# A change to a kernel

A Trainium2 kernel in raw Bass. Each change is traced through the code before it is run; then its result is given, and at the end why.

## The inputs

From the reference program:

~~~python
kernel_name = 'mk_gnn_ffn_d2_gnn_r8_d787f3'
~~~

The reference program's inputs, by name, type and shape:

~~~text
x: float32 [6250, 256]
src: int32 [106250]
dst: int32 [106250]
edge_weight: float32 [106250]
L0_ffn_Wr: float32 [256, 8]
L0_ffn_br: float32 [8]
L0_ffn_ln_g: float32 [8, 256]
L0_ffn_ln_b: float32 [8, 256]
L0_ffn_W1: float32 [8, 256, 1024]
L0_ffn_b1: float32 [8, 1024]
L0_ffn_W2: float32 [8, 1024, 256]
L0_ffn_b2: float32 [8, 256]
L1_gnn_W1: float32 [256, 256]
L1_gnn_b1: float32 [256]
L1_gnn_W2: float32 [256, 256]
L1_gnn_b2: float32 [256]
L1_gnn_gamma: float32 [256]
L1_gnn_beta: float32 [256]
L1_ffn_attention_mask: float32 [8, 1, 1, 512]
L1_ffn_wr: float32 [256, 1]
L1_ffn_br: float32 [1]
L1_ffn_w1: float32 [256, 1024]
L1_ffn_b1: float32 [1024]
L1_ffn_w2: float32 [1024, 256]
L1_ffn_b2: float32 [256]
~~~

## The kernel

This version passes the check below. Parts that the changes do not touch are left out, as marked.

~~~python
# ... lines 1 to 3 stand in the diff
P = 128
ALU = mybir.AluOpType
ACT = mybir.ActivationFunctionType
F32 = mybir.dt.float32
BF16 = mybir.dt.bfloat16
I32 = mybir.dt.int32
I16 = mybir.dt.int16
AX = mybir.AxisListType
FAR = 1.0e6
# ... lines 13 to 16 left out
        self.engine, self.sem, self.n, self.loop, self.k = engine, sem, 0, None, 0
# ... lines 18 to 29 left out
        _, _, per = self.loop
# ... lines 31 to 33 left out
def gnn_program(nc, x, src, dst, edge_weight, Wr, br, ln_g, ln_b, W1, b1, W2, b2,
                gW1, gb1, gW2, gb2, gamma, beta, fwr, fbr, fw1, fb1, fw2, fb2, out):
    N, D = x.shape
    E = src.shape[0]
    NE, H = W1.shape[0], W1.shape[2]
    T = -(-N // P)
    LAST = N - (T - 1) * P
    KC = D // P
    HC = H // P
# ... lines 43 to 49 left out
    NIT = -(-NI // P)
# ... lines 51 to 55 left out
    EP = 125
# ... lines 57 to 70 left out
    CH = 7
    NCH = T // CH
    assert CH * NCH == T
    PP = 2 * P
    NT = 2 * ((2 * N - NE) // PP + NE)
    KSEL = max(1, N // 2) - 1
    NF = -(-KSEL // P)
    FLAST = KSEL - (NF - 1) * P
    FPAD = T * P + P
    with ExitStack() as ctx:
        def sb(name, shape, dt=F32):
            return ctx.enter_context(nc.sbuf_tensor(name, shape, dt))
        def sem(name):
            return ctx.enter_context(nc.semaphore(name))
        def dram(name, shape, dt=F32):
            return nc.dram_tensor(name, shape, dt).ap()
        raw = dram("edges_as_given", [NBLK, 3, P], I32)
        rec = dram("edge_blocks", [NBLK, 3, P], I32)
# ... lines 89 to 91 left out
        x2_t = dram("residual_rows", [FPAD, D])
# ... lines 93 to 97 left out
        reg_a = sb("reg_a", [P, NE * KC * H])
        reg_b = sb("reg_b", [P, NE * HC * D])
# ... lines 100 to 108 left out
        WRS = sb("wrs", [P, KC, NE])
# ... lines 110 to 112 left out
        etab = sb("etab", [1, NT + 4], I32)
        slot_t = sb("slot_t", [P, 3 * (NT + 2)])
        XACCf = reg_a[:, 0:T * (D + 1)]
        XACC = XACCf.rearrange("p (t d) -> p t d", d=D + 1)
        X = XACC[:, :, 0:D]
        W1B = [reg_a[:, k * KC * H:(k + 1) * KC * H].rearrange("p (c h) -> p c h", c=KC) for k in range(2)]
# ... lines 119 to 122 left out
        w2s = reg_b[:, :].rearrange("p (e c d) -> p e c d", e=NE, c=HC)
        w2ff = reg_b[:, :]
        recs = reg_b[:, T * D:T * D + NIT * 3 * P].bitcast(I32).rearrange("p (k a j) -> p k a j", k=NIT, a=3)
# ... lines 126 to 131 left out
        SRCI = tables[:, 2 * NIP:3 * NIP].bitcast(I32)
# ... lines 133 to 137 left out
        fw1s = tables[:, 0:KC * H].rearrange("p (c h) -> p c h", c=KC)
        fw2s = tables[:, KC * H:KC * H + HC * D].rearrange("p (c d) -> p c d", c=HC)
# ... lines 140 to 142 left out
        def carve(start, *sizes):
            views, at = [], start
            for n in sizes:
                views.append(work[:, at:at + n])
                at += n
            assert at <= WORK
            return views
        DSTR, SRCR, DSTF, HIB, CMPD, CMPS, PADM, PADR = carve(0, EC + 2, EC, EC + 2, EC, EC // 2, EC // 2, W, 3 * P)
        DSTR, SRCR, PADR = DSTR.bitcast(I32), SRCR.bitcast(I32), PADR.bitcast(I32)
# ... lines 152 to 156 left out
        assert T * (D + 1) + (OHR + 8) * P <= NE * KC * H and OHR % 4 == 0 and NI % 4 == 0
        G, BOH8 = carve(0, UM * W, 2 * 246)
# ... lines 159 to 162 left out
        BOH8 = [b_[:, 1:10, :] for b_ in BOHP]
# ... lines 164 to 173 left out
        assert 24 * P + NIT * P // 2 <= NE * KC * H - T * (D + 1) and 24 * P + 8 * T <= NE * KC * H - T * (D + 1)
# ... lines 175 to 178 left out
        BLKF, BLKT = reg_b[0:1, at:at + NIP], reg_b[0:1, at + NIP:at + 2 * NIP].bitcast(I32)
        assert at + 2 * NIP <= NE * HC * D
# ... lines 181 to 183 left out
        SROW = ta[:, 8 * P:8 * P + NIT * P].bitcast(I32).rearrange("p (k j) -> p k j", j=P)
        SROWF = ta[:, 0:NIT * P].rearrange("p (k j) -> p k j", j=P)
        BSRC = tables[:, 3 * NIP:4 * NIP].bitcast(I32)
# ... lines 187 to 191 left out
        assert T * D + 3 * QW <= NE * HC * D and QW <= NE * D
        XR, XT, ZB = carve(0, 2 * CH * D, 2 * D, 2 * D)
        XR = XR.rearrange("p (s t d) -> p s t d", s=2, d=D)
        XT = XT.rearrange("p (s c n) -> p s c n", s=2, c=KC)
        ZB = ZB.rearrange("p (s d) -> p s d", s=2)
        TE = T * NE
        LG, PR, EQ, OHB, TOT, INC, TI = carve(0, TE, TE, TE, 2 * TE, 2 * TE, 2 * TE, 4 * T)
        A_OH = work[:, 0:8 * P]
        at = 9 * TE + 4 * T
        B_OH, C_OH = work[:, at:at + 16 * NT], work[:, at + 16 * NT:at + 24 * NT]
        assert 8 * P <= 3 * TE and at + 24 * NT <= WORK
# ... lines 203 to 205 left out
        INV = dict(moe=0, ffn=2 * T)
        IDT = INC[:, TE:TE + T]
        GT = INC[:, TE + T:TE + 3 * T].rearrange("p (s t) -> p s t", s=2)
        PR3, EQ3, LG3 = (a_.rearrange("p (t e) -> p t e", e=NE) for a_ in (PR, EQ, LG))
        OH1, OH2 = (OHB[:, k * TE:(k + 1) * TE].rearrange("p (t e) -> p t e", e=NE) for k in range(2))
# ... lines 211 to 221 stand in the diff
        GB2X = tb[:, (KC + 7) * D:(KC + 8) * D + 1]
        GW2X = tb[:, (KC + 8) * D + 1:(KC + 8) * D + 1 + KC * (D + 1)].rearrange("p (c d) -> p c d", c=KC)
        assert T * (D + 1) + (KC + 8) * D + 1 + KC * (D + 1) <= NE * HC * D
        FBR = BRB[:, NE:NE + 1]
        gate_t, gidx_t, sidx_t = (slot_t[:, k * (NT + 2):(k + 1) * (NT + 2)] for k in range(3))
        gidx_t, sidx_t = gidx_t.bitcast(I32), sidx_t.bitcast(I32)
# ... lines 228 to 232 left out
        PIDX = sm(32).bitcast(I32)
        POS, JUNK = sm(8), sm(64)
        CNT = sm(104)
        FIXS = sm(52)
        START1, START2, BASE, DELTA = (sm(T + 1) for _ in range(4))
        SEL = sm(8 * (MIX1 - MIX0))
        J14 = sm(NIT)
        ZERO = sm(2 * NT)
# ... lines 241 to 244 left out
        EPSC, EPSC2, ZEROC, PCOL = sm(1), sm(1), sm(1), sm(1)
        VAR2, RS1 = sm(T), sm(T)
        SGN = sm(T - 1)
        J7 = sm(NIT)
        ST, STI, BLF, ENF, NB49, INCL, OFF, KK, DK, TJ = (sm(T + 1) for _ in range(10))
        BSEL, KSL, ATB, ATK, ATC = (sm(NIT) for _ in range(5))
        BLKI = sm(NIT).bitcast(I32)
# ... lines 252 to 262 stand in the diff
        DISORDER = sm(1).bitcast(I32)
        assert taken[0] <= SMALL, taken[0]
        ps = [ctx.enter_context(nc.psum_tensor(f"bank{k}", [P, 512], F32)) for k in range(8)]
        sems = {}
        def z(name):
            if name not in sems:
                sems[name] = ctx.enter_context(nc.semaphore(name))
            return sems[name]
        def nodes(a, c, n=CH):
            return a[c * CH * P:(c * CH + n) * P, :].rearrange("(t p) d -> p t d", p=P)
        def row1(a, n):
            return a.rearrange("(a n) -> a n", a=1).to_broadcast([P, n])
# ... lines 275 to 282 left out
        NORMS = dict(ln0=("a", 0), ln1=("a", 1), ln3=("a", 2), ln5=("a", 3), ln4=("b", 0))
        def norms(tag, what, c=0):
            which, before = NORMS[tag]
            return z(f"norm_{what}_{which}"), c + before * NCH
# ... lines 287 to 290 left out
        def rows_out(k, before, n=None):
            each = (NCH + 1 - k) // 2
            return z(f"rows_out{k}"), 16 * (before * each + (each if n is None else n))
# ... lines 294 to 330 left out
        assert NFT * P <= N
        SEARCH = [(28, 3), (25, 3), (22, 3), (19, 3), (16, 3), (13, 3), (10, 3), (7, 3), (4, 3), (1, 3), (0, 1)]
        MOE = dict(tag="moe", tiles=NT, tiles_before=0, bias=4 * NE, gelu=ACT.Gelu, table=xn2_t, target=x2_t)
        FFN = dict(tag="ffn", tiles=NFT, tiles_before=NT, bias=4 * NE + NE * HC, gelu=ACT.Gelu_apprx_tanh, table=xn4_t, target=out)
        TILES_BEFORE = dict(rt=0, c1=T, c2=2 * T)
        CONV = dict(p1=0, p2=1)
# ... lines 337 to 345 left out
        def per_node(a_, n=NE):
            return a_.rearrange("p (t o) -> p t o", o=1).to_broadcast([P, a_.shape[1], n])
        def per_column(a_, n):
            return a_.rearrange("p (o d) -> p o d", o=1).to_broadcast([P, n, a_.shape[1]])
# ... lines 350 to 363 left out
        def _(sp):
# ... lines 365 to 370 left out
            for c in range(NCH):
                n = CH - (c == NCH - 1)
                sp.dma_start(X[:, c * CH:c * CH + n, :], nodes(x, c, n)).then_inc(z(f"x_in{c}"), 16)
            sp.dma_start(X[0:LAST, T - 1, :], x[(T - 1) * P:N, :]).then_inc(z(f"x_in{NCH - 1}"), 16)
            full = (NBLK - 1) * P
            for a, arr in enumerate((dst, src, edge_weight.bitcast(I32))):
# ... lines 377 to 415 left out
            for c in range(NCH + 3):
                if c < NCH:
                    sp.wait_ge(z("s_add"), NPR)
                    sp.dma_start(nodes(x2_t, c), X[:, c * CH:(c + 1) * CH, :]).then_inc(z("x1_out"), 16)
                if c >= 3:
                    sp.wait_ge(*norms("ln1", "norm", c - 2))
                    sp.dma_start(nodes(xn2_t, c - 3), ACC[:, (c - 3) * CH:(c - 2) * CH, 0:D]
                                 ).then_inc(z(f"rows_out{(c - 3) % 2}"), 16)
            sp.dma_start(x2_t[T * P:FPAD, :], X[:, 0, :]).then_inc(z("x1_out"), 16)
            sp.wait_ge(z("x1_out"), 16 * (NCH + 1))
            sp.wait_ge(*norms("ln1", "norm", NCH))
            sp.wait_ge(z("tile_mm"), T)
            for k in range(2):
                sp.wait_ge(*rows_out(k, 0))
            for e in range(NE):
                sp.dma_start(w2s[:, e, :, :], W2[e].rearrange("(c p) d -> p c d", p=P)).then_inc(z("w2_in"), 16)
            sp.wait_ge(z("experts_set"), 1)
            for j in range(NT // 2):
                e = expert(SP_, j)
                if j >= 2:
                    sp.wait_ge(z("net_mm1"), (j - 1) * HC)
                sp.dma_start(W1B[j % 2], W1[bass.ds(e, 1), :, :].rearrange("o (c p) h -> p (o c) h", p=P)
                             ).then_inc(z(f"w1_in{j % 2}"), 16)
            for k in range(2):
                sp.wait_ge(z(f"net_added{k}"), 16 * (NT // 2))
            for c in range(NCH):
                sp.dma_start(X[:, c * CH:(c + 1) * CH, :], nodes(x2_t, c)).then_inc(z(f"x_in{c}"), 16)
# ... lines 443 to 465 left out
            relays("p2")
# ... lines 467 to 469 left out
            for c in range(NCH):
# ... lines 471 to 474 left out
                sp.dma_start(nodes(out, c, n), X[:, c * CH:c * CH + n, :]).then_inc(z("sum_out"), 16)
            sp.dma_start(out[(T - 1) * P:N, :], X[0:LAST, T - 1, :]).then_inc(z("sum_out"), 16)
# ... lines 477 to 480 left out
            for k in range(2):
                sp.wait_ge(z(f"net_added{k}"), 16 * ((NT + NFT) // 2))
        @block.gpsimd
        def _(pool):
# ... lines 485 to 489 left out
            g.iota(PCOL, [[0, 1]], base=0, channel_multiplier=1, **ok).then_inc(z("const"), 1)
# ... lines 491 to 499 left out
            with pool.If(disorder(POOL_) > 0):
# ... lines 501 to 503 left out
                with pool.Fori(0, NBLK) as b_:
                    pool.dma_start(EDGE[:, :], raw[bass.ds(b_, 1), :, :].rearrange("b a j -> j (b a)"),
                                   allow_slow_non_contiguous=True).then_inc(z("fix_in"), 16)
                    pool.wait_ge(z("fix_idx"), b_ + 1)
# ... lines 508 to 515 left out
                    pool.wait_ge(z("fix_in"), b_ * 64 + 80)
# ... lines 517 to 532 left out
            def network(tag, tiles, tiles_before, table, target, **_):
                pairs, before = tiles // 2, tiles_before // 2
                def gather(j):
                    if j:
                        pool.wait_ge(z("net_tr"), j + before)
                    for h in range(2):
                        g.indirect_dma_start(GX[:, h, :], None, table,
                                             bass.IndirectOffsetOnAxis(ap=gidx_t[:, 2 * j + h:2 * j + h + 1], axis=0)
                                             ).then_inc(z(f"net_in{h}"), 16)
# ... lines 542 to 552 stand in the diff
                for j in range(pairs):
                    if j + 3 < pairs:
                        gather(j + 3)
                    scatter(j)
            def gathers(tag, table):
                for b_ in range(NBLK):
                    u = b_ % UC
                    if b_ >= UC and b_ % 4 == 0:
                        pool.wait_ge(z(f"{tag}_free"), b_ - UC + 4)
                    g.indirect_dma_start(GC[:, u, 0:D], None, table,
                                         bass.IndirectOffsetOnAxis(ap=BSRC[:, b_:b_ + 1], axis=0)
                                         ).then_inc(z(f"conv_in{u // 4}"), 16)
            pool.wait_ge(z("s_add"), NPR)
            pool.wait_ge(z("x1_out"), 16 * (NCH + 1))
            for k in range(2):
                pool.wait_ge(*rows_out(k, 0))
# ... lines 569 to 575 stand in the diff
            pool.wait_ge(z("bsrc_set"), 1)
            gathers("p1", conv1_t)
            for k in range(2):
                pool.wait_ge(*rows_out(k, 2))
            gathers("p2", conv2_t)
# ... lines 581 to 584 left out
        def _(act):
# ... lines 586 to 600 left out
            for c in range(NCH + 1):
                if c < NCH:
                    ln_std("ln0", c)
                if c >= 1:
                    ln_apply("ln0", c - 1, lambda i: X[:, (c - 1) * CH + i, :], lambda i: XN[:, (c - 1) * CH + i, :])
            act.wait_ge(z("edges_f"), 1)
            act.wait_ge(z("small_set"), 1)
            for b in range(B_ACT, T):
                astep(a.activation(CMPS[0:EP, :], HIS[0:EP, :], ACT.Sign, bias=SGN[0:EP, b - 1:b], scale=-1.0,
                                   accum_out=CNT[0:EP, 52 + b:53 + b]))
# ... lines 611 to 620 left out
            for q in range(EARLY, NQ):
                if by_act(q):
                    k, user = q // 2 % 2, hots_user(q)
                    act.wait_ge(z("s_rel"), q + 1)
                    for b_ in range(4):
                        ins = a.activation(DISTA[:, k, b_, :], IOTA[:], ACT.Abs, bias=relative(q)[:, b_:b_ + 1],
# ... lines 627 to 636 left out
            def scale_onehots(tag, tiles, steps):
                for n in range(steps):
                    t = n % T
                    act.wait_ge(z("inv_oh"), INV[tag] + n + 1)
                    a.activation(B_OH[:, n % 8, 0:tiles], C_OH[:, n % 8, 0:tiles], ACT.Copy, scale=IDT[:, t:t + 1]
                                 ).then_inc(z(f"{tag}_scaled"), 1)
            def network(tag, tiles, tiles_before, bias, gelu, **_):
                pairs, before = tiles // 2, tiles_before // 2
                act.wait_ge(z("slots"), 1 + (tag == "ffn"))
# ... lines 646 to 652 stand in the diff
                        a.activation(HT[j % 2][:, k, :], ps[1 + k // 2][:, k % 2 * PP:(k % 2 + 1) * PP], gelu,
                                     bias=PT[:, bass.ds(col, 1)]).then_inc(z("net_gelu"), 1)
            def evacuate(tag, t):
                act.wait_ge(z("tile_tr"), t + 1 + TILES_BEFORE[tag])
# ... lines 657 to 660 left out
            for c in range(NCH + 1):
                if c < NCH:
                    ln_std("ln1", c, 0, True)
                if c >= 1:
                    ln_apply("ln1", c - 1, lambda i: X[:, (c - 1) * CH + i, :], lambda i: ACC[:, (c - 1) * CH + i, 0:D], 0,
# ... lines 666 to 672 left out
            scale_onehots("moe", NT, 2 * T)
            network(**MOE)
            for c in range(NCH + 1):
                if c < NCH:
                    ln_std("ln3", c)
                if c >= 1:
                    if c >= 3:
                        act.wait_ge(*rows_out((c - 1) % 2, 1, (c - 1) // 2))
                    ln_apply("ln3", c - 1, lambda i: X[:, (c - 1) * CH + i, :], lambda i: XR[:, (c - 1) % 2, i, :])
# ... lines 682 to 699 left out
            inv_root("di", RM)
# ... lines 701 to 710 left out
            target_hots("p2")
# ... lines 712 to 717 left out
            def normed4(t):
                act.wait_ge(*norms("ln4", "scale", t // CH + 1))
                row = a.activation(ACC[:, t, 0:D], X[:, t, :], ACT.Identity, bias=NB[:, 1, t:t + 1], scale=RS[:, 1, t:t + 1])
                ins = a.activation(X[:, t, :], X[:, t, :], ACT.Identity, bias=NB[:, 1, t:t + 1], scale=RS1[:, t:t + 1])
# ... lines 722 to 742 left out
        def _(v):
# ... lines 744 to 758 left out
            def ln_scale(tag, c, s=0, extra=None, twice=False, plus_one=None):
                w_ = slice(c * CH, (c + 1) * CH)
# ... lines 761 to 773 left out
                v.scalar_tensor_tensor(n, MV[:, s, w_, 0], -1.0, r, ALU.mult, ALU.mult).then_inc(norms(tag, "scale")[0], 1)
# ... lines 775 to 806 left out
            for b in range(1, T):
                step(v.tensor_scalar(CMPD[0:EP, :], HID[0:EP, :], float(b), None, ALU.is_lt, ALU.add,
                                     accum_out=CNT[0:EP, b:b + 1]))
            step(v.scalar_tensor_tensor(CMPD[0:EP, :], DSTF[0:EP, 0:EC], 0.0, DSTF[0:EP, 1:EC + 1], ALU.add, ALU.is_gt,
                                        accum_out=CNT[0:EP, 50:51]))
            v.engine_nop().then_inc(z("counted"), 1)
            for b in range(1, B_ACT):
                step(v.tensor_scalar(CMPD[0:EP, :], HIS[0:EP, :], float(b), None, ALU.is_lt, ALU.add,
                                     accum_out=CNT[0:EP, 52 + b:53 + b]))
            v.engine_nop().then_inc(z("counted"), 1)
            def attributes(st, nblk, j_of, groups, pair):
# ... lines 818 to 840 left out
                for k in range(groups):
                    v.tensor_scalar(JUNK[:, 0:T - 1], OFF[:, 1:T], j_of[:, k:k + 1], None, ALU.is_le, ALU.add,
                                    accum_out=BSEL[:, k:k + 1])
# ... lines 844 to 846 left out
                w_ = slice(0, groups)
# ... lines 848 to 876 left out
            with v.If(disorder(DVE_) > 0):
                fix = Chain(v, z("fix_step"))
                with v.Fori(0, NBLK) as b_:
                    fix.enter(b_, 0, 12)
                    v.wait_ge(z("fix_in"), b_ * 64 + 32)
                    v.wait_ge(z("fix_rank"), b_ * 2 + 1)
# ... lines 883 to 886 left out
                    v.wait_ge(z("fix_rank"), b_ * 2 + 2)
                    fix(v.scalar_tensor_tensor(JUNK[:, 0:T], ps[5][:, 0:T], 1.0, BOH[:, 0:T], ALU.mult, ALU.mult,
                                                accum_out=EF[:, 1:2]))
# ... lines 890 to 894 left out
                    v.wait_ge(z("fix_count"), b_ + 1)
# ... lines 896 to 904 left out
            row_out(lambda o_, i_: v.tensor_scalar(o_, i_, float(D), None, ALU.mult).then_inc(z("row_used"), 1),
# ... lines 906 to 956 left out
            def in_columns(a_, n):
                return a_.rearrange("p (j o) -> p j o", o=1).to_broadcast([P, a_.shape[1], n])
# ... lines 959 to 996 left out
            def pair_tables():
# ... lines 998 to 1002 left out
                for k in range(0, NIT, 3):
                    w_ = min(3, NIT - k)
# ... lines 1005 to 1009 left out
                    if k == 3:
                        at = 8 * MIX0 - 3 * P
                        step(v.tensor_scalar(SEL, bank[:, at:at + 8 * (MIX1 - MIX0)], float(NBA), None, ALU.is_ge))
# ... lines 1013 to 1016 left out
                step(v.scalar_tensor_tensor(BLKF[:, 0:NI], BLKT[:, 0:NI], -float(UC), BLKF[:, 0:NI], ALU.mult, ALU.add))
                step(v.tensor_scalar(ROW_C, BLKF[:, 0:NI], float(D + 1), None, ALU.mult))
                step(v.tensor_scalar(ENDS[:, 0:P], IOTA[:], 4.0, 3.0, ALU.mult, ALU.add))
                step(v.tensor_scalar(ENDS[:, P:NB4], IOTA[:, 0:NB4 - P], 4.0, 4.0 * P + 3.0, ALU.mult, ALU.add))
                v.tensor_tensor(CMPB, in_columns(ATK[:, 0:NIT], NB4), per_column(ENDS, NIT), ALU.is_le
                                ).then_inc(z("pair_diag"), 1)
                yield True
# ... lines 1024 to 1026 left out
                for part, (st, nblk, q0) in enumerate(((START1, NBA, 0), (START2, NBB, QUADS[0]))):
                    groups, n = GROUPS[part], 2 * QUADS[part]
                    for _ in attributes(st, nblk, J14, groups, True):
                        yield False
                    if part:
                        step(v.tensor_scalar(ATK[:, 0:groups], ATK[:, 0:groups], float(BASE2 // P), None, ALU.add))
                    w_ = slice(2 * q0, 2 * q0 + n)
                    for attr, to, scale in ((ATB, ROW_SA[:, w_], float(D + 1)), (ATK, ROW_SB[:, w_], 1.0),
                                            (ATC, CSP[:, w_], 1.0)):
                        diagonal(attr[:, 0:groups])
                        yield True
# ... lines 1038 to 1041 left out
            def s_relative(q):
                v.wait_ge(*landings(q))
                v.tensor_tensor(relative(q).rearrange("p (k s) -> p k s", s=2),
                                QG[landing(q)][:, :, D + 1].rearrange("p (k s) -> p k s", s=2),
                                in_columns(CSP[:, 2 * q:2 * q + 2], 2), ALU.subtract).then_inc(z("s_rel"), 1)
            def s_onehots(q):
# ... lines 1048 to 1051 left out
                v.tensor_tensor(hots(q), per_column(IOTA[:], 4),
                                in_columns(relative(q), P), ALU.is_equal).then_inc(z("s_oh"), 1)
# ... lines 1054 to 1104 left out
            def invert(tag, tiles, steps, value):
                low, high = (HILO[:, k, :, :].rearrange("p s t -> p (s t)") for k in (1, 0))
                for n in range(0, steps, 4):
# ... lines 1108 to 1110 left out
                    v.tensor_tensor(C_OH[:, k:k + m, 0:tiles], per_column(IOTA[:, 0:tiles], m), in_columns(high[:, n:n + m], tiles),
                                    ALU.is_equal).then_inc(z("inv_oh"), m)
                    v.tensor_tensor(A_OH[:, k:k + m, :], per_column(IOTA[:], m), in_columns(low[:, n:n + m], P), ALU.is_equal)
                    v.wait_ge(z("inv_oh"), INV[tag] + n + m)
                    v.tensor_tensor(B_OH[:, k:k + m, tiles:2 * tiles], C_OH[:, k:k + m, 0:tiles], in_columns(value[:, n:n + m], tiles),
                                    ALU.mult).then_inc(z("inv_gate"), m)
                v.wait_ge(z(f"{tag}_inv"), steps + 1)
                r, free = A_OH.rearrange("p s n -> p (s n)")[:, 0:tiles], B_OH.rearrange("p s n -> p (s n)")[:, 0:tiles]
                step(v.tensor_scalar(r, ps[2][:, 0:tiles], 1.0, 0.0, ALU.subtract, ALU.max))
                step(v.tensor_copy(gidx_t[:, 0:tiles], r))
                step(v.tensor_scalar(free, ps[2][:, 0:tiles], 0.0, SC[:, 0:1], ALU.is_equal, ALU.mult))
                step(v.scalar_tensor_tensor(r, ps[2][:, 0:tiles], -1.0, free, ALU.add, ALU.add))
                step(v.tensor_copy(sidx_t[:, 0:tiles], r))
                step(v.tensor_copy(gate_t[:, 0:tiles], ps[2][:, tiles:2 * tiles]))
                v.engine_nop().then_inc(z("slots"), 1)
            def places(pos, n):
                step(v.tensor_copy(TII[:, 0, 0:n, :], pos[:, 0:n, :]))
                step(v.tensor_scalar(TII[:, 1, 0:n, :], TII[:, 0, 0:n, :], P - 1, None, ALU.bitwise_and))
                step(v.tensor_scalar(TII[:, 0, 0:n, :], TII[:, 0, 0:n, :], 7, None, ALU.arith_shift_right))
                step(v.tensor_copy(HILO[:, :, 0:n, :], TII[:, :, 0:n, :]))
            def network(tag, tiles, tiles_before, **_):
                pairs, before = tiles // 2, tiles_before // 2
                experts = tag == "moe"
                def normed(j, e):
                    v.wait_ge(z("net_tr"), j + 1 + before)
                    if j:
                        v.wait_ge(z("net_mm1"), (j + before) * HC)
                    if experts:
                        for c in range(KC):
                            ins = v.tensor_scalar(XE[:, c, :], ps[0][:, c * PP:(c + 1) * PP],
                                                  PT[:, bass.ds(e * KC + c, 1)],
                                                  PT[:, bass.ds(e * KC + (NE * KC + c), 1)], ALU.mult, ALU.add)
                    else:
# ... lines 1144 to 1160 stand in the diff
                        es[j] = expert(DVE_, j) if experts else None
                        normed(j, es[j])
                    if j >= 2:
                        result(j - 2, es.pop(j - 2))
            def score_parts():
                v.wait_ge(z("beta_in"), T)
                step(v.tensor_tensor(GFB, GAMB, FWRB, ALU.mult))
                yield
                for c in range(KC):
                    step(v.scalar_tensor_tensor(DUMP, GW2X[:, c, 0:D], 1.0, GFB, ALU.mult, ALU.mult,
                                                accum_out=GW2X[:, c, D:D + 1]))
                    yield
                step(v.scalar_tensor_tensor(DUMP, GB2X[:, 0:D], 1.0, GFB, ALU.mult, ALU.mult, accum_out=GB2X[:, D:D + 1]))
                v.engine_nop().then_inc(z("column_set"), 1)
                yield
                for total, row in ((MINUS_G, GFB), (MINUS_F, FWRB)):
                    step(v.tensor_reduce(total, row, AX.X, ALU.add))
                    step(v.tensor_scalar(total, total, -1.0, None, ALU.mult))
                    yield
# ... lines 1180 to 1185 stand in the diff
                    if i % 4 == 0:
                        offs = table_offsets(DVE_, ROW_D[:, i:i + 4], (T - 1) * (D + 1))
                    v.wait_ge(z(f"{tag}_mm"), i + 1)
                    if i:
                        v.wait_ge(z("conv_add"), CONV[tag] * NI + i)
                    acc = ACCf[:, bass.ds(offs[i % 4], D + 1)]
                    v.tensor_tensor(acc, acc, ps[i % 8][:, 0:D + 1], ALU.add).then_inc(z("conv_add"), 1)
                    if side is not None and i % 8 == 6:
                        next(side, None)
# ... lines 1195 to 1198 left out
            for c in range(NCH + 1):
                if c < NCH:
                    ln_stats("ln1", c, lambda i: X[:, c * CH + i, :])
# ... lines 1202 to 1221 left out
            step(v.tensor_tensor(LG3, l3, per_node(RS1), ALU.mult))
            step(v.tensor_tensor(LG3, LG3, per_column(BRB[:, 0:NE], T), ALU.add))
            step(v.tensor_reduce(RM, LG3, AX.X, ALU.max))
            step(v.tensor_tensor(LG3, LG3, per_node(RM), ALU.subtract))
            v.engine_nop().then_inc(z("logits_set"), 1)
            v.tensor_scalar(DESC, IOTA[:, 0:NE], -1.0, float(NE), ALU.mult, ALU.add)
            v.memset(VAL, 1.0)
            step(v.tensor_scalar(SC[:, 0:1], PCOL, float(N + 1), None, ALU.add))
            step(v.tensor_scalar(VAL[:, T - 1:T], PCOL, float(LAST), None, ALU.is_lt))
            v.wait_ge(z("exp_set"), 1)
            step(v.tensor_reduce(RM, PR3, AX.X, ALU.add))
            step(v.reciprocal(RM, RM))
            step(v.tensor_tensor(PR3, PR3, per_node(RM), ALU.mult))
            def largest(oh, m):
                step(v.tensor_reduce(m, PR3, AX.X, ALU.max))
                step(v.tensor_tensor(EQ3, PR3, per_node(m), ALU.is_equal))
                step(v.tensor_tensor(EQ3, EQ3, per_column(DESC, T), ALU.mult))
                step(v.tensor_reduce(RM, EQ3, AX.X, ALU.max))
                step(v.tensor_tensor(oh, EQ3, per_node(RM), ALU.is_equal))
# ... lines 1241 to 1243 left out
            step(v.tensor_tensor(RM, GT[:, 0, :], GT[:, 1, :], ALU.add))
            step(v.reciprocal(RM, RM))
            for k, oh in enumerate((OH1, OH2)):
                step(v.tensor_tensor(GT[:, k, :], GT[:, k, :], RM, ALU.mult))
                step(v.tensor_tensor(oh, oh, per_node(VAL), ALU.mult))
# ... lines 1249 to 1252 left out
            step(v.memset(EQ, 1.0))
            step(v.tensor_tensor_scan(INC[:, 0:TE], EQ, EXC, 0.0, ALU.mult, ALU.add))
            step(v.tensor_tensor(EXC, INC[:, 0:TE], EXC, ALU.subtract))
            end, start = INC[:, 0:TE].rearrange(et, e=NE)[:, :, T - 1], EXC.rearrange(et, e=NE)[:, :, 0]
            step(v.tensor_tensor(TLN, end, start, ALU.subtract))
            step(v.tensor_scalar(TLN, TLN, float(PP - 1), None, ALU.add))
# ... lines 1259 to 1262 left out
            step(v.tensor_tensor(TOFF, TOFF, TLN, ALU.subtract))
            step(v.scalar_tensor_tensor(PB, TOFF, float(PP), start, ALU.mult, ALU.subtract))
            r3 = ps[0][:, 0:TE].rearrange("p (t e) -> p t e", e=NE)
            step(v.tensor_tensor(PA, r3, EXC.rearrange("p (e t) -> p t e", e=NE), ALU.add))
            step(v.tensor_tensor(PA, PA, per_column(PB, T), ALU.add))
            for k, oh in enumerate((OH1, OH2)):
                step(v.tensor_tensor(oh, oh, PA, ALU.mult))
                step(v.tensor_reduce(PK[:, k, :], oh, AX.X, ALU.add))
            step(v.tensor_scalar(RM, VAL, -FAR, FAR, ALU.mult, ALU.add))
            for k in range(2):
                step(v.tensor_tensor(PK[:, k, :], PK[:, k, :], RM, ALU.add))
            step(v.tensor_scalar(IDT, IOTA[:, 0:T], float(P), PCOL, ALU.mult, ALU.add))
            step(v.tensor_scalar(IDT, IDT, 1.0, None, ALU.add))
            places(PK, 2)
            ef = work[:, 0:NT // 2]
            step(v.tensor_scalar(ef, IOTA[:, 0:NT // 2], TOFF[:, 1:2], None, ALU.is_ge))
            for e in range(2, NE):
                step(v.scalar_tensor_tensor(ef, IOTA[:, 0:NT // 2], TOFF[:, e:e + 1], ef, ALU.is_ge, ALU.add))
            step(v.tensor_copy(etab[0:1, 0:NT // 2], ef[0:1, :]))
            v.engine_nop().then_inc(z("experts_set"), 1)
            invert("moe", NT, 2 * T, GT.rearrange("p s t -> p (s t)"))
            v.wait_ge(z("b2_in"), 16)
            network(**MOE)
            for c in range(NCH + 1):
                if c < NCH:
                    v.wait_ge(z(f"x_in{c}"), 16 * (2 + (c == NCH - 1)))
                    ln_stats("ln3", c, lambda i: X[:, c * CH + i, :])
# ... lines 1290 to 1296 left out
            item_sums("p1")
            v.wait_ge(z("conv_add"), NI)
            step(v.tensor_scalar(RM, ACC[:, :, D], 1.0, None, ALU.max))
            inv_root("di", DI, RM)
# ... lines 1301 to 1305 left out
            for t in range(T):
                if t >= 2:
                    v.wait_ge(z("relu1"), t - 1)
                product("c1", D, t, ZB[:, t % 2, :], GB1B).then_inc(z("lin1"), 1)
                v.tensor_tensor(X[:, t, :], X[:, t, :], BETB, ALU.add).then_inc(z("beta_in"), 1)
            v.memset(ACCf, 0.0).then_inc(z("acc_zero"), 1)
            for k in range(2):
# ... lines 1313 to 1319 stand in the diff
                v.wait_ge(*norms("ln5", "norm", c + 1))
                step(v.tensor_tensor(ACC[:, w_, 0:D], ACC[:, w_, 0:D], per_column(GAMB, CH), ALU.mult))
            for t in range((NCH + 2) * CH + 1):
# ... lines 1323 to 1333 left out
                if 0 <= c4 < NCH:
                    w_ = slice(c4 * CH, (c4 + 1) * CH)
                    if at == 3:
                        residual(c4)
                    if at == 4:
                        step(v.tensor_tensor(X[:, w_, :], X[:, w_, :], ACC[:, w_, 0:D], ALU.add))
                    if at == 5:
                        ln_stats("ln4", c4, lambda i: X[:, c4 * CH + i, :], 1)
                if t == (NCH + 1) * CH:
# ... lines 1343 to 1345 left out
                    step(v.tensor_tensor(WV, T1, WV, ALU.add))
            step(v.scalar_tensor_tensor(T1, MV[:, 1, :, 0], MINUS_F, WV, ALU.mult, ALU.add))
            step(v.tensor_tensor(T1, T1, RS[:, 1, :], ALU.mult))
            step(v.tensor_scalar(WV, T1, FBR, None, ALU.add))
            ROUND = [0]
            def counted(ins, n=1):
                ins.then_inc(z("cnt_set"), 1)
                ROUND[0] += 1
                v.wait_ge(z("cnt_sum"), ROUND[0])
                return ps[1][:, 0:n]
            def count(scores, bound, op):
                return counted(v.scalar_tensor_tensor(T1, scores, bound, VAL, op, ALU.mult, accum_out=CNTS[:, 0:1]))
            THR, SIGN, KTH, NEED = (SC[:, k:k + 1] for k in range(2, 6))
            CAND, KEEP = SC[:, 6:13], SC[:, 13:20]
            total = count(WV, ZEROC, ALU.is_ge)
# ... lines 1361 to 1378 stand in the diff
                step(v.tensor_tensor(THR, THR, SC[:, 20:21], ALU.max))
            step(v.tensor_scalar(THR, THR, SIGN, None, ALU.mult))
            total = count(WV, THR, ALU.is_gt)
            step(v.tensor_scalar(NEED, total, -1.0, float(KSEL), ALU.mult, ALU.add))
            step(v.scalar_tensor_tensor(EQ[:, 0:T], WV, THR, VAL, ALU.is_equal, ALU.mult))
            def prefix(n):
# ... lines 1385 to 1388 left out
                step(v.tensor_tensor(EXC[:, 0:T], INC[:, 0:T], EXC[:, 0:T], ALU.subtract))
# ... lines 1390 to 1392 left out
            step(v.scalar_tensor_tensor(RM, r, NEED, EQ[:, 0:T], ALU.is_lt, ALU.mult))
            step(v.scalar_tensor_tensor(T1, WV, THR, VAL, ALU.is_gt, ALU.mult))
            step(v.tensor_tensor(EQ[:, 0:T], RM, T1, ALU.add))
            r = prefix(2)
            step(v.tensor_scalar(IDT, IOTA[:, 0:T], float(P), PCOL, ALU.mult, ALU.add))
            step(v.scalar_tensor_tensor(RM, IDT, float(KSEL), r, ALU.add, ALU.subtract))
            step(v.tensor_tensor(T1, r, RM, ALU.subtract))
            step(v.tensor_tensor(T1, T1, EQ[:, 0:T], ALU.mult))
            step(v.tensor_tensor(T1, T1, RM, ALU.add))
            step(v.tensor_scalar(RM, VAL, -FAR, FAR, ALU.mult, ALU.add))
            step(v.tensor_tensor(PK[:, 0, :], T1, RM, ALU.add))
            step(v.tensor_tensor(WV, WV, EQ[:, 0:T], ALU.mult))
            step(v.tensor_scalar(IDT, IDT, 1.0, None, ALU.add))
            places(PK, 1)
            invert("ffn", NFT, T, WV)
# ... lines 1408 to 1410 left out
        def _(pe):
            def totals(c, at, tag):
                if tag == "d":
                    pe.wait_ge(z("counted"), 1)
                else:
                    pe.wait_ge(z("counted"), 2)
                    pe.wait_ge(z("a_step"), T - B_ACT)
                    pe.matmul(ps[0][:, 104:156], ONES[0:64, :], CNT[0:64, at:at + 52], start=True, stop=True)
                pe.matmul(ps[0][:, at:at + 52], ONES[:], CNT[:, at:at + 52], start=True, stop=True
# ... lines 1420 to 1436 left out
            with pe.If(disorder(PE_) > 0):
                pe.matmul(ps[5][:, 0:T], ONES[0:1, :], ST[0:1, 0:T], start=True, stop=False, skip_group_check=True
                          ).then_inc(z("fix_rank"), 1)
                with pe.Fori(0, NBLK) as b_:
                    pe.wait_ge(z("fix_tile"), b_ + 1)
                    pe.matmul(ps[5][:, 0:T], TRIB[:, 0, :], BOH[:, 0:T], start=False, stop=False,
                              skip_group_check=True).then_inc(z("fix_rank"), 1)
                    pe.wait_ge(z("fix_src"), b_ + 1)
                    pe.matmul(ps[6][:, 0:52], ONES[:], FIXS, start=False, stop=False, skip_group_check=True
                              ).then_inc(z("fix_count"), 1)
                    pe.wait_ge(z("fix_idx"), b_ + 1)
# ... lines 1448 to 1482 left out
            def sorted_sum(q):
                pe.wait_ge(*hots_made(q))
                pe.wait_ge(*landings(q))
                for pr in (2 * q, 2 * q + 1):
                    before = bank_user(pr)
                    if before is not None:
                        pe.wait_ge(z("s_add"), before + 1)
                    for k in range(2):
                        b_ = 2 * (pr % 2) + k
                        pe.matmul(ps[sum_bank(pr)][:, 0:D + 1], hots(q)[:, b_, :], QG[landing(q)][:, b_, 0:D + 1],
# ... lines 1493 to 1521 left out
            def tile_products(tag, t, width, rhs, bank, at, between=None):
                def transposes(t_):
                    if t_ >= 2:
                        pe.wait_ge(z("tile_xt"), t_ - 1 + TILES_BEFORE[tag])
                    for c in range(KC):
# ... lines 1527 to 1535 left out
                for c in range(KC):
                    ins = pe.matmul(ps[bank][:, at:at + width], XT[:, t % 2, c, :], rhs(c), start=(c == 0),
                                    stop=(c == KC - 1))
                ins.then_inc(z("tile_mm"), 1)
            def network(tag, tiles, tiles_before, **_):
                pairs, before = tiles // 2, tiles_before // 2
                experts = tag == "moe"
                def transposes(j):
                    for h in range(2):
                        pe.wait_ge(z(f"net_in{h}"), 16 * (j + 1 + before))
                    if j:
                        pe.wait_ge(z("net_xe"), j + before)
                    for h in range(2):
                        for c in range(KC):
                            ins = pe.transpose(ps[0][:, c * PP + h * P:c * PP + (h + 1) * P],
                                               GX[:, h, c * P:(c + 1) * P], IDENT[:])
                    ins.then_inc(z("net_tr"), 1)
                def product1(j):
                    pe.wait_ge(z("net_xe"), j + 1 + before)
                    if experts:
                        pe.wait_ge(z(f"w1_in{j % 2}"), 16 * (j // 2 + 1))
                    for k in range(HC):
                        if j and k % 2 == 0:
                            pe.wait_ge(z("net_gelu"), (j - 1 + before) * HC + k + 2)
                        for c in range(KC):
                            w_ = (W1B[j % 2] if experts else fw1s)[:, c, k * P:(k + 1) * P]
                            ins = pe.matmul(ps[1 + k // 2][:, k % 2 * PP:(k % 2 + 1) * PP], w_, XE[:, c, :],
                                            start=(c == 0), stop=(c == KC - 1))
# ... lines 1564 to 1577 stand in the diff
                for j in range(pairs + 1):
                    if j < pairs:
                        es[j] = expert(PE_, j) if experts else None
                        product1(j)
# ... lines 1582 to 1585 left out
            def inversion(tag, tiles, steps):
                pe.matmul(ps[2][:, 0:2 * tiles], ONES[0:1, :], ZERO[0:1, 0:2 * tiles], start=True, stop=False,
                          skip_group_check=True).then_inc(z(f"{tag}_inv"), 1)
                for n in range(steps):
                    pe.wait_ge(z(f"{tag}_scaled"), n + 1)
                    pe.wait_ge(z("inv_gate"), INV[tag] + n + 1)
                    pe.matmul(ps[2][:, 0:2 * tiles], A_OH[:, n % 8, :], B_OH[:, n % 8, 0:2 * tiles], start=False,
# ... lines 1593 to 1626 left out
            inversion("moe", NT, 2 * T)
# ... lines 1628 to 1639 left out
            item_products("p2")
# ... lines 1641 to 1646 left out
            for n, (_, bits) in enumerate([(0, 1)] + SEARCH + [(0, 1)]):
                pe.wait_ge(z("cnt_set"), n + 1)
                w_ = (1 << bits) - 1
                pe.matmul(ps[1][:, 0:w_], ONES[:], CNTS[:, 0:w_], start=True, stop=True).then_inc(z("cnt_sum"), 1)
            for n in range(2):
                pe.wait_ge(z("mark_set"), n + 1)
                pe.matmul(ps[0][:, 0:T], TRI[:], EQ[:, 0:T], start=True, stop=True)
                pe.matmul(ps[1][:, 64:64 + T], ONES[:], EQ[:, 0:T], start=True, stop=True).then_inc(z("mark_rank"), 1)
# ... lines 1655 to 1660 left out
def kernel(**inputs):
    import numpy as _np
    import concourse.bacc as _bacc
    from concourse import mybir as _mybir
    from concourse.bass_utils import run_bass_kernel_spmd as _run
# ... lines 1666 to 1677 left out
~~~

## The check

Each version is built for the chip and then run in the instruction-level simulator with its race detector on. The run must end, and the outputs must be finite and agree with the reference within bounds. A version can fail by a data race, a semaphore race, a deadlock, NaN or inf, wrong values, a read of memory that it has not written, or a refusal by the build. The simulator fills memory that was never written with NaN and refuses most reads of bytes that still belong to an earlier tile. The race detector takes semaphore waits and drains, with what follows from them, as order. Queue order serves between TensorE's matmuls and transposes, except in the row-tile case below; on another engine it does not order a compute instruction's write after an earlier compute instruction's read, whatever the distance. It also counts as data races, when nothing orders them, two engines on one PSUM bank and 32-partition quadrant, reads included; two matmuls from different row tiles of one tiling mode into one bank and quadrant; and two Pool instructions in which different Q7 cores both read or both write the same 16 partitions, the cores being counted from each operand's start partition. A wait on an engine's compute instruction covers its earlier compute instructions. Most reads of SBUF or PSUM bytes last written under another tensor's name are refused, padding included.

## Change 1, to the kernel above

~~~diff
--- before.py
+++ after.py
@@ -1,3 +1,4 @@
+import itertools
 from contextlib import ExitStack
 import concourse.bass as bass
 from concourse import mybir
@@ -211,11 +212,11 @@
         EXC, PA = TOT[:, 0:TE], TOT[:, TE:2 * TE].rearrange("p (t e) -> p t e", e=NE)
         HILO = TI[:, 0:4 * T].rearrange("p (h s t) -> p h s t", h=2, s=2)
         TII = EQ[:, 0:4 * T].bitcast(I32).rearrange("p (h s t) -> p h s t", h=2, s=2)
-        HTB, GX, XE, YO, HS = carve(0, HC * PP, 2 * D, KC * PP, 2 * D, D)
+        HTB, GX, XE, YO, HS = carve(0, HC * PP, 2 * D, KC * PP, 4 * D, D)
         HT = [h_.rearrange("p (c n) -> p c n", c=HC) for h_ in (HTB, tables[:, 4096:4096 + HC * PP])]
         GX = GX.rearrange("p (h d) -> p h d", h=2)
         XE = XE.rearrange("p (c n) -> p c n", c=KC)
-        YO = YO.rearrange("p (h d) -> p h d", h=2)
+        YO = YO.rearrange("p (b h d) -> p b h d", b=2, h=2)
         tb = reg_b[:, T * (D + 1):]
         GW1 = tb[:, 0:KC * D].rearrange("p (c d) -> p c d", c=KC)
         GB1B, GAMB, BETB, FB2B, FWRB, GFB, DUMP = (tb[:, (KC + k) * D:(KC + k + 1) * D] for k in range(7))
@@ -252,11 +253,13 @@
         STI = STI.bitcast(I32)
         VAL = sm(T)
         WV = sm(T)
+        HITS = EQ[:, 0:7 * T].rearrange("p (k t) -> p k t", t=T)
         RM, PK = sm(T), sm(2 * T).rearrange("p (s t) -> p s t", s=2)
         DESC, TOFF, TLN, PB = (sm(NE) for _ in range(4))
         TLI = sm(NE).bitcast(I32)
         SC = sm(24)
         CNTS = sm(7)
+        BITS, SOME = CNT[:, 0:77].bitcast(I32).rearrange("p (r k) -> p r k", k=7), START1[:, 0:T]
         MINUS_G, MINUS_F = sm(1), sm(1)
         EDGE = sm(3).bitcast(I32)
         EF, EI = sm(4), sm(3).bitcast(I32)
@@ -542,11 +545,12 @@
                 def scatter(j):
                     for h in range(2):
                         pool.wait_ge(z("net_out"), 2 * (j + before) + h + 1)
-                        if j or h:
-                            pool.wait_ge(z(f"net_added{1 - h}"), 16 * (j + before + h))
+                        if j and h == 0 and tag == "moe":
+                            for k in range(2):
+                                pool.wait_ge(z(f"net_added{k}"), 16 * (j + before))
                         g.indirect_dma_start(target, bass.IndirectOffsetOnAxis(
                             ap=sidx_t[:, 2 * j + h:2 * j + h + 1], axis=0),
-                            YO[:, h, :], None, compute_op=ALU.add).then_inc(z(f"net_added{h}"), 16)
+                            YO[:, j % 2, h, :], None, compute_op=ALU.add).then_inc(z(f"net_added{h}"), 16)
                 pool.wait_ge(z("slots"), 1 + (tag == "ffn"))
                 for j in range(min(3, pairs)):
                     gather(j)
@@ -569,7 +573,7 @@
             network(**MOE)
             for k in range(2):
                 pool.wait_ge(z(f"net_added{k}"), 16 * (NT // 2))
-            pool.wait_ge(z("net_mm2"), NT // 2)
+            pool.wait_ge(z("net_mm2"), NT)
             g.memset(ACCf, 0.0).then_inc(z("acc_zero"), 1)
             for k in range(2):
                 pool.wait_ge(*rows_out(k, 1))
@@ -646,7 +650,7 @@
                 for j in range(pairs):
                     e = expert(ACT_, j) if tag == "moe" else None
                     if j >= 2:
-                        act.wait_ge(z("net_mm2"), j - 1 + before)
+                        act.wait_ge(z("net_mm2"), 2 * (j - 1 + before))
                     for k in range(HC):
                         col = bias + k if e is None else e * HC + (bias + k)
                         act.wait_ge(z("net_mm1"), (j + before) * HC + k // 2 * 2 + 2)
@@ -1144,17 +1148,16 @@
                         ins = v.tensor_copy(XE.rearrange("p c n -> p (c n)"), ps[0][:, 0:KC * PP])
                     ins.then_inc(z("net_xe"), 1)
                 def result(j, e):
-                    v.wait_ge(z("net_mm2"), j + 1 + before)
-                    if j:
-                        for h in range(2):
-                            v.wait_ge(z(f"net_added{h}"), 16 * (j + before))
                     b_ = B2B[:, bass.ds(e * D, D)] if experts else FB2B
-                    v.tensor_tensor(YO, ps[5 + j % 2][:, :].rearrange("p (h d) -> p h d", h=2), per_column(b_, 2),
-                                    ALU.add).then_inc(z("net_y"), 1)
-                    v.wait_ge(z("net_y"), j + 1 + before)
                     for h in range(2):
-                        v.tensor_scalar(YO[:, h, :], YO[:, h, :], gate_t[:, 2 * j + h:2 * j + h + 1], None, ALU.mult
-                                        ).then_inc(z("net_out"), 1)
+                        n = 2 * (j + before) + h
+                        v.wait_ge(z("net_mm2"), n + 1)
+                        if j >= 2:
+                            v.wait_ge(z(f"net_added{h}"), 16 * (j - 1 + before))
+                        v.tensor_tensor(YO[:, j % 2, h, :], ps[5 + n % 3][:, 0:D], b_, ALU.add).then_inc(z("net_y"), 1)
+                        v.wait_ge(z("net_y"), n + 1)
+                        v.tensor_scalar(YO[:, j % 2, h, :], YO[:, j % 2, h, :], gate_t[:, 2 * j + h:2 * j + h + 1], None,
+                                        ALU.mult).then_inc(z("net_out"), 1)
                 es = {}
                 for j in range(pairs + 2):
                     if j < pairs:
@@ -1180,6 +1183,14 @@
                 for t in range(T):
                     step(v.scalar_tensor_tensor(DUMP, X[:, t, :], 1.0, FWRB, ALU.mult, ALU.mult, accum_out=WV[:, t:t + 1]))
                     yield
+            def search_parts():
+                for r, (low, bits) in enumerate(SEARCH):
+                    for k in range((1 << bits) - 1):
+                        ins = v.tensor_scalar(BITS[:, r, k:k + 1], ZEROC.bitcast(I32), (k + 1) << low, None, ALU.bitwise_or)
+                    step(ins)
+                    yield
+                step(v.tensor_scalar(SOME, VAL, 1.0, None, ALU.subtract))
+                yield
             def item_sums(tag, side=None):
                 v.memset(GC[:, :, D:D + 1], 1.0).then_inc(z("conv_one"), 1)
                 for i in range(NI):
@@ -1313,7 +1324,7 @@
                 v.wait_ge(*rows_out(k, 2))
             v.wait_ge(z("acc_zero"), 2)
             v.engine_nop().then_inc(z("conv_ready"), 1)
-            item_sums("p2", score_parts())
+            item_sums("p2", itertools.chain(score_parts(), search_parts()))
             v.wait_ge(z("conv_add"), 2 * NI)
             def residual(c):
                 w_ = slice(c * CH, (c + 1) * CH)
@@ -1361,18 +1372,15 @@
             step(v.tensor_scalar(SIGN, total, float(KSEL), None, ALU.is_ge))
             step(v.tensor_scalar(KTH, SIGN, float(2 * KSEL - N - 1), float(N - KSEL + 1), ALU.mult, ALU.add))
             step(v.tensor_scalar(SIGN, SIGN, 2.0, -1.0, ALU.mult, ALU.add))
-            step(v.tensor_scalar(RM, WV, SIGN, None, ALU.mult))
+            step(v.scalar_tensor_tensor(RM, WV, SIGN, VAL, ALU.mult, ALU.mult))
+            step(v.tensor_tensor(RM, RM, SOME, ALU.add))
             step(v.memset(THR, 0.0))
-            for low, bits in SEARCH:
+            for r, (low, bits) in enumerate(SEARCH):
                 n = (1 << bits) - 1
-                for k in range(n):
-                    ins = v.tensor_scalar(CAND[:, k:k + 1].bitcast(I32), THR.bitcast(I32), (k + 1) << low, None,
-                                          ALU.bitwise_or)
-                step(ins)
-                for k in range(n):
-                    ins = v.scalar_tensor_tensor(EQ[:, T * k:T * k + T], RM, CAND[:, k:k + 1], VAL, ALU.is_ge,
-                                                 ALU.mult, accum_out=CNTS[:, k:k + 1])
-                total = counted(ins, n)
+                step(v.tensor_tensor(CAND[:, 0:n].bitcast(I32), BITS[:, r, 0:n], THR.bitcast(I32).to_broadcast([P, n]),
+                                     ALU.bitwise_or))
+                step(v.tensor_tensor(HITS[:, 0:n, :], per_column(RM, n), in_columns(CAND[:, 0:n], T), ALU.is_ge))
+                total = counted(v.tensor_reduce(CNTS[:, 0:n], HITS[:, 0:n, :], AX.X, ALU.add), n)
                 step(v.tensor_scalar(KEEP[:, 0:n], total, KTH, 3.0e38, ALU.is_ge, ALU.mult))
                 step(v.tensor_tensor(KEEP[:, 0:n], CAND[:, 0:n], KEEP[:, 0:n], ALU.min))
                 step(v.tensor_reduce(SC[:, 20:21], KEEP[:, 0:n], AX.X, ALU.max))
@@ -1564,14 +1572,15 @@
                         ins.then_inc(z("net_mm1"), 1)
                 def product2(j, e):
                     pe.wait_ge(z("net_gelu"), (j + 1 + before) * HC)
-                    if j >= 2:
-                        pe.wait_ge(z("net_y"), j - 1 + before)
                     for h in range(2):
+                        n = 2 * (j + before) + h
+                        if n >= 3:
+                            pe.wait_ge(z("net_y"), n - 2)
                         for k in range(HC):
                             w_ = w2ff[:, bass.ds(e * (HC * D) + k * D, D)] if experts else fw2s[:, k, :]
-                            ins = pe.matmul(ps[5 + j % 2][:, h * D:(h + 1) * D], HT[j % 2][:, k, h * P:(h + 1) * P], w_,
+                            ins = pe.matmul(ps[5 + n % 3][:, 0:D], HT[j % 2][:, k, h * P:(h + 1) * P], w_,
                                             start=(k == 0), stop=(k == HC - 1))
-                    ins.then_inc(z("net_mm2"), 1)
+                        ins.then_inc(z("net_mm2"), 1)
                 pe.wait_ge(z("slots"), 1 + (not experts))
                 es = {}
                 transposes(0)
~~~

### Trace

1. The hunks, in order.
 - `itertools` is imported.
 - `YO` grows from `2 * D` to `4 * D` and becomes `[p, b, h, d]`; `HS` moves up by `2 * D`.
 - New views are `HITS` (over `EQ`), `BITS` (over `CNT[:, 0:77]`) and `SOME` (over `START1`).
 - `scatter` drops its wait before each DMA. It keeps one only for moe at `h == 0`, and reads `YO[:, j % 2, h, :]`.
 - The waits on `net_mm2` on Pool and ACT double.
 - `result` works per half, on banks `5 + n % 3`.
 - `search_parts` is added and chained to `item_sums("p2")`.
 - The search rounds use `HITS`, `BITS` and `tensor_reduce`.
 - `product2` works per half and increments `net_mm2` twice a pair.

2. Sizes. `ps[5 + j % 2][:, :].rearrange("p (h d) -> p h d", h=2)` in the old code gives D = 256, so KC = 2. `T = CH * NCH` with counts in 52-column groups fits T = 49. `tables[:, 4096:...]` behind `fw1s` and `fw2s` fits H = 1024 and HC = 8. NE = 8 is then consistent with the asserts. The carve needs 2048 + 512 + 512 + 1024 + 256 = 4352 floats. `at + 24 * NT <= WORK` with at = 9·392 + 196 = 3724 and NT near 112 already requires about 6400, so the space fits.

3. Banks. Does bank 7 collide with anything? The network uses bank 0 for transposes, 1 to 4 for `net_mm1` and now 5 to 7. PE enters after `pe.wait_ge(z("slots"), ...)`, which covers VectorE's earlier reads. `net_gelu` before each `product2` covers ACT's earlier reads. At n = 3 PE returns to bank 5 and waits `net_y` >= 1, which is the read of n = 0. At n = 2j + 1 it waits for 2j - 1. VectorE reads bank n after `net_mm2` >= n + 1. Different n within three lie in different banks. This closes.

4. Counts and cycles. `net_mm2` ends at NT after moe, matching Pool's new wait. ACT at j waits 2(j - 1 + before), so both halves of j - 2 have left `HT[j % 2]`. PE runs one pair late (`range(pairs + 1)`), so `product2(j-1)`, half 1, needs `net_y` from half 0 of `result(j-2)`. VectorE does that in its iteration j, after `normed(j)`, whose transposes and `product1(j-1)` come earlier on PE. `result(j)` needs the scatter of j - 2, which follows `gather(j + 1)` and hence `net_tr` >= j + 1; that holds long before VectorE's trip j + 2. The tail has no `normed`. No cycle shows. Lines 1582 to 1585 are left out.

5. `YO` reuse. Half h of slot j % 2 is rewritten after `net_added{h}` >= 16(j - 1 + before), meant as the scatter of j - 2. Is the wait unambiguous? In moe, Pool at j waits for both semaphores at 16j before issuing, so each has one DMA in flight. It closes there.

6. In ffn the `tag == "moe"` test removes that wait. Take j = 11: `scatter(10)`, half 0, needs only `net_out` from `result(10)`. `scatter(9)`, half 0, can still be in flight on the same `net_added0`. `result(11)` waits 16(10 + before), which some of the increments of `scatter(10)` can help meet. The Trainium skill's page on DMA says each engine's completion is a separate increment, and that two DMAs in flight on one semaphore let such a wait pass early. That is a semaphore race in the later network, and nothing printed on Pool orders the two scatters.

7. Scatter targets in ffn. Do two unordered accumulates meet a row? `RM = IDT + KSEL - r` gives unselected nodes the slots after KSEL, and `assert NFT * P <= N` fills every slot with a distinct node. Rows are unique, so the rows themselves do not overlap.

8. Scatter targets in moe. A pair belongs to one expert and a node picks two different experts, so real rows are unique within a pair. Empty slots are another matter. `SC[:, 0:1]` is PCOL + N + 1. `free` is that value where the slot is empty, and `r = ps - 1 + free`, so an empty slot at partition p gets row N + p, the same in every tile. Before the change half 1 waited for half 0 through `net_added{1 - h}`. Now, at h = 1, only `net_out` is awaited, which is VectorE's work and says nothing of the DMA of half 0.

9. Can both halves of one pair have an empty slot at the same p? There are (2N - NE)//256 + NE pairs. With typical counts several pairs at the end are wholly empty, so both halves target rows N to N + 127. If no pair is spare, every expert's last pair holds about one node, leaving half 1 empty and half 0 nearly so. So some pair overlaps for any routing. The DMAs are `compute_op=ALU.add` into `x2_t`, read and written, on the same bytes with no wait between them. The Trainium skill's DMA page says an accumulate beside another access of the same bytes loses additions unless the earlier semaphore is awaited, and that one queue does not order DMAs. The values fall in padding rows below FPAD, so real outputs need not change, but the accesses are unordered. A check that treats the whole target as written would see the conflict too.

10. Search tables. `BITS[:, r, k]` is written from `ZEROC` OR'd with `(k + 1) << low`, and `step(ins)` covers the writes. The round reads only `0:n`. `CNT` and `START1` served the edge counts and `pair_tables`, long before p2. `next(side)` fires once in eight items: `score_parts` needs at least 55 calls and `search_parts` 12. `ENDS[:, P:NB4]` suggests more than 512 blocks, hence at least about 70 calls if NI is blocks plus tiles; lines 1195 to 1198 are left out.

11. Search operands. `per_column(RM, n)` and `in_columns(CAND, T)` are both [P, n, T]. `HITS` stays in the 7T columns that `EQ` gave before. `THR.bitcast(I32).to_broadcast([P, n])` and `bitwise_or` are int32 on VectorE. Padding scores become 0 - 1 = -1, below every positive candidate, and the THR floor is 0, so dropping VAL from the counting is sound. `tensor_reduce` sums 0/1 in fp32. This closes.

12. Ranking. The scatter pair of moe runs first and its overlap on rows N + p follows for any routing. The shared-semaphore wait of ffn comes later. The doubt is whether the detector resolves rows of an indirect accumulate. The forecast is a data race on `x2_t` between the two scatters of one pair, with the ffn semaphore race behind it.

Verdict before the run: it fails with a data race (chance of passing: 30 in 100).

### Result

The version failed with a data race.

~~~text
RaceCondition: Single-core race (core 0)
READ(residual_rows) without proper synchronization with prior op WRITE(residual_rows) that updates net_added0 to 336, but this READ only waited on net_added0 >= 320. Both are SDMA packets (numbered per (queue, engine) ring, over the whole run, in the order their producers registered them): prior is packet #975 on SWDGE queue 0 (qPoolDynamic) engine 0; current is packet #976 on SWDGE queue 0 (qPoolDynamic) engine 0: same ring (engine 0), but no packet from #975 up to (not including) #976 carries DMB, and a bit on the later packet itself orders nothing before it. Remedy: DMB on the earlier packe [cut]
Prior Instruction I-15554 :  PL DMACopy out=[dt.float32@residual_rows_set:[[256, 6400], [1, 256]]] in=[dt.float32@work_set+3072:[[6700, 128], [1, 256]], dt.int32@slot_t_set+268:[[342, 128], [1, 1]], R[Pool_last_index_15552]] queue=qPoolDynamic mode=Copy oob_is_err=True cce_op=AluOpType.add single_packet=False ant_dge_precooked=False  update:S[net_added0]+=16
Current Instruction I-15558 :  PL DMACopy out=[dt.float32@residual_rows_set:[[256, 6400], [1, 256]]] in=[dt.float32@work_set+3328:[[6700, 128], [1, 256]], dt.int32@slot_t_set+269:[[342, 128], [1, 1]], R[Pool_last_index_15556]] queue=qPoolDynamic mode=Copy oob_is_err=True cce_op=AluOpType.add single_packet=False ant_dge_precooked=False  update:S[net_added1]+=16
~~~

## Trying a fix

Steps 8 and 9 found this fault. I-15554 and I-15558 are halves 0 and 1 of moe pair 20: net_added0 reaches 336 = 16 * 21, and only 320 was awaited. Half 1 needs that count. The ffn slip of step 6 needs its own wait.

~~~diff
--- before.py
+++ after.py
@@ -546,7 +546,9 @@
                     for h in range(2):
                         pool.wait_ge(z("net_out"), 2 * (j + before) + h + 1)
-                        if j and h == 0 and tag == "moe":
-                            for k in range(2):
-                                pool.wait_ge(z(f"net_added{k}"), 16 * (j + before))
+                        if tag == "moe":
+                            if j or h:
+                                pool.wait_ge(z(f"net_added{1 - h}"), 16 * (j + before + h))
+                        elif j:
+                            pool.wait_ge(z(f"net_added{h}"), 16 * (j + before))
                         g.indirect_dma_start(target, bass.IndirectOffsetOnAxis(
                             ap=sidx_t[:, 2 * j + h:2 * j + h + 1], axis=0),
~~~

In moe every scatter again follows the one before it, so shared padding rows are ordered. In ffn the rows are distinct and each semaphore has one scatter in flight, so the wait in result is unambiguous. Both waits name earlier scatters, so no cycle arises, and no space changes. The risk is a later fault hidden so far: unordered ffn halves on out, the third bank, or the new search tables over CNT and START1. Chance of passing: 77 in 100.

The patched version passed the check.

The run confirms that the conditional waits order the `residual_rows` scatters; the patched version was not run on a chip. They cure the fault and give up the change's overlap of the two moe halves, while ffn's halves may still overlap. The `elif j:` branch mends step 6's slip, but no run tested it alone. Separate padding rows for the two halves, with `FPAD` enlarged, would be another place to mend.

## Why change 1 failed

The kernel before the change waited `net_added{1 - h}` before every scatter but the first of each network (`if j or h:`), which protected the shared padding rows.

The rule that decides is the Trainium skill's, on its page on DMA: an accumulate must wait for the semaphore of an earlier DMA on the same bytes. The message adds that a shared ring gives no such order.

On a chip (not run) the lost update should not matter. An empty slot's gate, copied from `ps[2]`, is 0, so both scatters add zero to padding rows. Here only the checker objects.

The trace in hindsight. The forecast before the first run was right. Steps 8 and 9 decided it: one padding row per partition, and no wait at h = 1.

Step 9 is false in "every expert's last pair holds about one node". With no spare pair, the last pairs share 204 nodes beyond one each, so one may hold 205. With NE = 8 the smallest still holds at most 26, so the overlap stands.

Step 2's sizes were inferred; the message confirms 3072, T = 49 (6400 rows) and NT = 112. With T = 49, NT = 112 leaves NE = 8, or 9 for a few N, and 9 would put `at + 24 * NT` past the 6700 columns of `work_set`. Step 10 leans on left-out lines.

The first report being pair 20, not pair 0, bears on step 12's doubt: likely the detector resolves rows. No run reported step 6's ffn fault. In the patched version each ffn scatter after the first pair waits for the previous one on its own semaphore.

To carry over. When a wait between two accumulating scatters is removed, check the indices of the empty slots as well as the real ones: padding rows shared by both DMAs overlap even where every real row is unique.
